# A change to a kernel

A Trainium2 kernel in raw Bass. Each change is traced through the code before it is run; then its result is given, and at the end why.

## The inputs

From the reference program:

~~~python
kernel_name = 'mk_seq_preln_d1_jaxref_r4_5041c6'
~~~

The reference program's inputs, by name, type and shape:

~~~text
L0_attn_x: float32 [8, 1024, 256]
L0_attn_Wq: float32 [256, 256]
L0_attn_bq: float32 [256]
L0_attn_Wk: float32 [256, 256]
L0_attn_bk: float32 [256]
L0_attn_Wv: float32 [256, 512]
L0_attn_bv: float32 [512]
L0_attn_Wg: float32 [256, 512]
L0_attn_bg: float32 [512]
L0_attn_Wo: float32 [512, 256]
L0_attn_bo: float32 [256]
L0_ffn_gate_w: float32 [16, 256]
L0_ffn_gate_b: float32 [16]
L0_ffn_We1: float32 [16, 256, 128]
L0_ffn_be1: float32 [16, 128]
L0_ffn_We2: float32 [16, 128, 256]
L0_ffn_be2: float32 [16, 256]
L0_ffn_We3: float32 [16, 256, 128]
L0_ffn_be3: float32 [16, 128]
L0_ffn_ws1: float32 [256, 256]
L0_ffn_bs1: float32 [256]
L0_ffn_ws2: float32 [256, 256]
L0_ffn_bs2: float32 [256]
L0_ffn_ws3: float32 [256, 256]
L0_ffn_bs3: float32 [256]
~~~

## The kernel

This version passes the check below. Parts that the changes do not touch are left out, as marked.

~~~python
from contextlib import ExitStack
import numpy as np
import concourse.bass as bass
from concourse import mybir
F32 = mybir.dt.float32
BF16 = mybir.dt.bfloat16
I32 = mybir.dt.int32
ALU = mybir.AluOpType
ACT = mybir.ActivationFunctionType
AX = mybir.AxisListType.X
B, S, D = 8, 1024, 256
H, KD, VD = 16, 16, 32
HH = H // 2
VW = VD + 1
E, TOPK, G, TOPK_G, INTER = 16, 2, 4, 2, 128
P = 128
NCH = B * S // P
REG = B * S
NT = B * S * TOPK // P + E
SLOTS = E * REG + E * P
LAST_ROW = SLOTS - P
EPS = 1e-5
BIG = 3.0e38
C_ID, C_CAUSAL, C_BLOCK = 0, 128, 256
C_HEAD = C_BLOCK + HH * VW
C_IOM = C_HEAD + HH
C_LT = C_IOM + E
C_REG = C_LT + G * G
C_PRE = C_REG + E
C_TILE = C_PRE + 128
C_N = C_TILE + NT
def constants():
# ... lines 33 to 45 left out
    rotary = np.concatenate(parts, 1).astype(f)
    floor = (EPS * np.cumsum(np.exp(decay[None, :] * np.arange(S)[:, None]), 0)).astype(f)
    c = np.zeros((P, C_N), f)
    i = np.arange(P)
    c[:, C_ID:C_ID + P] = np.eye(P)
    c[:, C_CAUSAL:C_CAUSAL + P] = i[None, :] >= i[:, None]
    c[:, C_BLOCK:C_BLOCK + HH * VW] = (i[:, None] // KD) == (np.arange(HH * VW)[None, :] // VW)
    c[:, C_HEAD:C_HEAD + HH] = (i[:, None] // KD) == np.arange(HH)[None, :]
    c[:, C_IOM:C_IOM + E] = np.arange(E) - E
    c[:, C_LT:C_LT + G * G] = (np.arange(G)[None, :] < np.arange(G)[:, None]).reshape(-1)
    c[:, C_REG:C_REG + E] = np.arange(E) * REG
    c[:, C_PRE:C_PRE + P] = i[:, None] < i[None, :]
    c[:, C_TILE:C_TILE + NT] = np.arange(NT)
    return rotary, floor, c
def some(n):
    return not isinstance(n, int) or n > 0
def build(nc, x, Wq, bq, Wk, bk, Wv, bv, Wg, bg, Wo, bo, gate_w, gate_b, We1, be1, We2, be2, We3, be3,
          ws1, bs1, ws2, bs2, ws3, bs3, rotary, floor, const, out):
    xn2_rows = nc.dram_tensor("xn2_rows", [B * S, D], F32, kind="Internal").ap()
    slot_token = nc.dram_tensor("slot_token", [SLOTS, 1], I32, kind="Internal").ap()
    y_rows = nc.dram_tensor("y_rows", [NT * P, D], F32, kind="Internal").ap()
    bias_parts = nc.dram_tensor("bias_parts", [3, E + 1, 512], BF16, kind="Internal").ap()
    with ExitStack() as ctx:
        def sb(name, shape, dt=F32, scope=ctx):
            return scope.enter_context(nc.sbuf_tensor(name, shape, dt))
        bank = [ctx.enter_context(nc.psum_tensor(f"bank{i}", [P, 512], F32)) for i in range(4)]
        s_bank = [ctx.enter_context(nc.psum_tensor(f"s_bank{i}", [P, 512], F32)) for i in range(2)]
        o_bank = ctx.enter_context(nc.psum_tensor("o_bank", [P, 2, 512], F32))
        cst = sb("cst", [P, C_N])
        stream = sb("stream", [P, NCH, D])
        w13 = sb("w13", [P, 2, E, 2 * INTER])
        ones_bf = sb("ones_bf", [P, P], BF16)
        base = sb("base", [P, E])
        all_slots = sb("all_slots", [P, NCH // B, 2, B])
        all_w = sb("all_w", [P, NCH // B, 2, B])
        n_tiles = sb("n_tiles", [P, 4, E])
        tile_row = sb("tile_row", [1, NT], I32)
        tile_exp = sb("tile_exp", [1, NT], I32)
        with ExitStack() as first:
            def sa(name, shape, dt=F32):
                return sb(name, shape, dt, first)
            wqk = sa("wqk", [P, 2, 512])
            wv = sa("wv", [P, 2, 512])
            wg = sa("wg", [P, 2, 512])
            wo = sa("wo", [P, 4, D])
            ws13 = sa("ws13", [P, 2, 512])
            ws2_sb = sa("ws2_sb", [P, 2, D])
            gw = sa("gw", [P, 2, E])
            bias_qkv = sa("bias_qkv", [3, 2, 512], BF16)
            gb_bc = sa("gb_bc", [P, E])
            bg_col = sa("bg_col", [P, 4])
            bs_col = sa("bs_col", [P, 4])
            bias_o = sa("bias_o", [3, 512], BF16)
            before_bf = sa("before_bf", [P, P], BF16)
            tab = sa("tab", [P, 2, 2, 512])
            floor_tab = sa("floor_tab", [P, S // P, H])
            vmean = sa("vmean", [P, 2, H])
            vmean_b = sa("vmean_b", [3, H])
            state = sa("state", [P, B, 2, HH * VW])
            xn = sa("xn", [P, D])
            xnT = sa("xnT", [P, 2, P])
            qk = sa("qk", [P, 512])
            qk_cos = sa("qk_cos", [P, 512])
            qk_rot = sa("qk_rot", [P, 512])
            qkT = sa("qkT", [P, 4, P])
            q_split = sa("q_split", [P, 2, HH, P])
            val = sa("val", [P, H, VW])
            gate_silu = sa("gate_silu", [P, 2, 4, P])
            probs = sa("probs", [P, 4, 2, 2, P])
            squares = sa("squares", [P, 2, HH * VW])
            normed = sa("normed", [P, H * VD])
            gated = sa("gated", [P, 4, P])
            kv_new = sa("kv_new", [P, 2, HH * VW])
            stats = sa("stats", [P, 2, 6])
            mean_var = sa("mean_var", [P, 2, 2])
# ... lines 121 to 144 left out
            def sc(name, shape, dt=F32):
                return sb(name, shape, dt, second)
# ... lines 147 to 175 left out
        q = {n: ctx.enter_context(nc.semaphore(n)) for n in names}
        def each(name, n):
            return [ctx.enter_context(nc.semaphore(f"{name}{u}")) for u in range(n)]
# ... lines 179 to 181 left out
        W_DMAS, B_DMAS = 10, 8
# ... lines 183 to 185 left out
        bpart = gate_silu[0:E + 1, :, :, :].rearrange("p a m n -> p (a m n)").bitcast(BF16)[:, 0:3 * 512]\
            .rearrange("p (k n) -> p k n", k=3)
        bias_f = q_split[0:3, 0, :, :].rearrange("p h n -> p (h n)").rearrange("p (a n) -> p a n", a=2)
        bpart3 = gated[0:3, :, :].rearrange("p m n -> p (m n)").bitcast(BF16).rearrange("p (a n) -> p a n", a=1)
        bsum = xn2[0:3, :, :].rearrange("p a n -> p (a n)").bitcast(BF16)
        zeros_i = probs[:, :, :, :, :].rearrange("p g h e s -> p (g h e s)").bitcast(I32)[:, 0:SLOTS // P]
        def alone(eng, count):
            if not isinstance(count, int):
                eng.to_reg(count)
            eng.wait_ge(q["const_in"], 16)
            return count
        COUNTS_AT, SLOTS_AT, SCATTERS_AT = 5, 6, 7
        @blk.sync
        def _(sp):
            sp.dma_start(cst[:, :], const).then_inc(q["const_in"], 16)
            by_pos = x.rearrange("b (c p) d -> c p b d", p=P)
            sp.dma_start(stream[:, 0:B, :], by_pos[0]).then_inc(q["x_in"], 16)
            for dst, src in ((brows[0:E, 0:INTER], be1), (brows[0:E, INTER:D], be3), (brows[0:E, D:512], be2),
                             (brows[E:E + 1, 0:D], bo.rearrange("(a n) -> a n", a=1)),
                             (brows[E:E + 1, D:512], bs2.rearrange("(a n) -> a n", a=1))):
                sp.dma_start(dst, src).then_inc(q["brow_in"], 16)
            kp = "(k p) n -> p k n"
            for dst, src in (
                (wqk[:, :, 0:D], Wq), (wqk[:, :, D:512], Wk), (wv[:, :, :], Wv), (wg[:, :, :], Wg),
                (wo[:, :, :], Wo), (ws13[:, :, 0:D], ws1), (ws13[:, :, D:512], ws3), (ws2_sb[:, :, :], ws2),
            ):
                sp.dma_start(dst, src.rearrange(kp, p=P)).then_inc(q["w_in"], 16)
            for k in range(2):
                sp.dma_start(gw[:, k, :], gate_w[:, k * P:(k + 1) * P].rearrange("e p -> p e"),
                             allow_slow_non_contiguous=True).then_inc(q["w_in"], 16)
            for dst, src in ((bg_col[:, :], bg), (bs_col[:, 0:2], bs1), (bs_col[:, 2:4], bs3)):
                sp.dma_start(dst, src.rearrange("(m p) -> p m", p=P),
                             allow_slow_non_contiguous=True).then_inc(q["b_in"], 16)
            for dst, src in ((bias_f[:, 0, 0:D], bq), (bias_f[:, 0, D:512], bk), (bias_f[:, 1, :], bv)):
                sp.dma_start(dst, src.partition_broadcast(3)).then_inc(q["b_in"], 16)
            sp.dma_start(gb_bc[:, :], gate_b.partition_broadcast(P)).then_inc(q["b_in"], 16)
            sp.dma_start(floor_tab[:, :, :], floor.rearrange("(c p) h -> p c h", p=P)).then_inc(q["b_in"], 16)
            rot = rotary.rearrange("(c p) (a n) -> c p a n", p=P, a=2)
            for c in range(2):
                sp.dma_start(tab[:, c, :, :], rot[c]).then_inc(q["rot_in"], 16)
                sp.wait_ge(q["rot_in"], 16 * (c + 1))
            sp.wait_ge(q["parts_ready"], 1)
            for k in range(3):
                sp.dma_start(bias_parts[k], bpart[:, k, :]).then_inc(q["part_out"], 16)
            sp.wait_ge(q["part_out"], 48)
            sp.dma_start(bias_o[:, :], bias_parts[:, E, :]).then_inc(q["bias_in"], 16)
            sp.wait_ge(q["zeros_ready"], 1)
            sp.dma_start(slot_token.rearrange("(p n) a -> p (n a)", p=P), zeros_i).then_inc(q["zero_in"], 16)
            sp.wait_ge(q["x_in"], 16)
            for c in range(1, S // P):
                sp.dma_start(stream[:, c * B:(c + 1) * B, :], by_pos[c]).then_inc(q["x_in"], 16)
                sp.wait_ge(q["x_in"], 16 * (c + 1))
            for k in range(2):
                sp.dma_start(w13[:, k, :, 0:INTER], We1.rearrange("e (k p) i -> k p e i", p=P)[k]).then_inc(q["expert_in"], 16)
                sp.dma_start(w13[:, k, :, INTER:D], We3.rearrange("e (k p) i -> k p e i", p=P)[k]).then_inc(q["expert_in"], 16)
            def store(t, par):
                sp.wait_ge(q["xn2_ready"], alone(sp, t + 1))
                sp.dma_start(xn2_rows[bass.ds(t * P, P), :], xn2[:, par, :]).then_inc(xn2_stored[par], 16)
            for t in range(B):
                store(t, t % 2)
            with sp.Fori(0, S // P // 2 - 1) as j:
                for par in range(2):
                    sp.wait_ge(q["rot_ready"], alone(sp, (2 * j + par + 1) * B))
                    sp.dma_start(tab[:, par, :, :], rot[bass.ds(2 * j + par + 2, 1)].rearrange("c p a n -> (c p) a n"))\
                        .then_inc(q["rot_in"], 16)
                    for t in range(B):
                        store((2 * j + par + 1) * B + t, t % 2)
            for t in range(NCH - B, NCH):
                store(t, t % 2)
            sp.wait_ge(q["tiles_ready"], 1)
            sp.dma_start(bias_e[:, :, :], bias_parts[:, 0:E, :]).then_inc(q["second_in"], 16)
            sp.dma_start(w2[:, :, :], We2.rearrange("e i d -> i e d")).then_inc(q["second_in"], 16)
            for u in range(4):
                row = sp.value_load(tile_row[0:1, u:u + 1], min_val=0, max_val=LAST_ROW)
                sp.dma_start(tile_id[u][:, :], slot_token[bass.ds(row, P), :]).then_inc(id_in[u], 16)
            with sp.Fori(1, NT // 4) as j:
                for u in range(4):
                    row = sp.value_load(tile_row[0:1, bass.ds(4 * j + u, 1)], min_val=0, max_val=LAST_ROW)
                    sp.wait_ge(row_in[u], alone(sp, 16 * j))
                    sp.dma_start(tile_id[u][:, :], slot_token[bass.ds(row, P), :]).then_inc(id_in[u], 16)
            out_pos = out.rearrange("b (c p) d -> c p b d", p=P)
            for c in range(S // P):
                sp.wait_ge(q["sum_done"], (c + 1) * B)
                sp.dma_start(out_pos[c], stream[:, c * B:(c + 1) * B, :]).then_inc(q["out_done"], 16)
            sp.wait_ge(q["out_done"], 16 * (S // P))
        @blk.tensor
        def _(pe):
            def norm_transpose():
                for k in range(2):
                    tr = pe.transpose(bank[3][:, k * P:(k + 1) * P], xn[:, k * P:(k + 1) * P], ident)
                tr.then_inc(q["xnT_ready"], 1)
            def route_counts(c):
                pe.wait_ge(q["picks_ready"], c + 1)
                at = 272
                pe.matmul(bank[2][:, at:at + B * E], before_bf[:, :], picks_bf[:, :, :], start=True, stop=False)
                for b in range(1, B):
                    pe.matmul(bank[2][:, at + b * E:at + B * E], ones_bf[:, :], picks_bf[:, 0:B - b, :],
                              start=False, stop=(b == B - 1))
                for b in range(B):
                    mm = pe.matmul(bank[2][:, at + B * E:at + (B + 1) * E], ones_bf[:, :], picks_bf[:, b, :],
                                   start=(b == 0), stop=(b == B - 1))
                return mm
            def slot(i, u, counts_of=None, head=True, tail=True):
                t = i - 1
# ... lines 290 to 303 left out
                if tail:
                    if some(t):
                        pe.wait_ge(q["y_taken"], t)
                    pe.wait_ge(q["normed_ready"], t + 1)
                    for m in range(4):
                        tr = pe.transpose(bank[2][:, m * P:(m + 1) * P], normed[:, m * P:(m + 1) * P], ident)
                    tr.then_inc(q["nT_ready"], 1)
                if head:
                    for m in range(4):
                        for k in range(2):
                            mm = pe.matmul(bank[3][:, m * P:(m + 1) * P], wg[:, k, m * P:(m + 1) * P], xnT[:, k, :],
                                           start=(k == 0), stop=(k == 1))
                    mm.then_inc(q["gT_ready"], 1)
                if head:
                    pe.wait_ge(q["v_taken"], i + 1)
# ... lines 319 to 322 left out
                if tail:
# ... lines 324 to 328 left out
                    for k in range(4):
                        pe.matmul(bank[0][:, 0:D], gated[:, k, :], wo[:, k, :], start=(k == 0), stop=False)
                    pe.matmul(bank[0][:, 0:D], ones_bf[0:3, :], bias_o[:, 0:D], start=False, stop=True)\
                        .then_inc(q["wo_ready"], 1)
                if head:
# ... lines 334 to 336 left out
                    pe.wait_ge(q["xn2_ready"], t + 1)
                    for k in range(2):
                        tr = pe.transpose(bank[2][:, k * P:(k + 1) * P], xn2[:, 1 - u % 2, k * P:(k + 1) * P], ident)
                    tr.then_inc(q["xn2T_ready"], 1)
                if head:
                    scores(i, 3)
                    pe.wait_ge(q["state_ready"], i + 1)
                    pe.wait_ge(q["qcopy_ready"], i + 1)
                    if tail:
                        pe.wait_ge(q["gT_taken"], i + 1)
                        pe.wait_ge(q["xn2T_taken"], t + 1)
                    for half in range(2):
                        if tail:
                            for n in range(4 * half, 4 * half + 4):
                                hidden(n, t)
                        pe.matmul(o_bank[:, half, 0:HH * VW], qkT[:, half, :], state[:, u, half, :],
                                  start=True, stop=False)
                        for h in range(HH):
                            if half == 0 and h % 2 == 0:
                                pe.wait_ge(q["s_taken"], 4 * i + 1 + h // 2)
                            mm = pe.matmul(o_bank[:, half, h * VW:(h + 1) * VW], probs[:, h // 2, half, h % 2, :],
                                           val[:, half * HH + h, :], start=False, stop=(h == HH - 1))
                    mm.then_inc(q["o_ready"], 1)
                else:
                    pe.wait_ge(q["xn2T_taken"], t + 1)
                    for n in range(8):
                        hidden(n, t)
                if head:
                    if tail:
                        pe.wait_ge(q["wo_taken"], t + 1)
                    else:
                        pe.wait_ge(q["qk_taken"], i + 1)
                    for half in range(2):
                        if half == 1:
                            pe.wait_ge(q["qcopy_ready"], i + 1)
                        pe.matmul(bank[half][:, 0:HH * VW], qk_rot[:, D + half * P:D + (half + 1) * P],
                                  val[:, half * HH:(half + 1) * HH, :], start=True, stop=True)\
                            .then_inc(q["kv_ready"], 1)
                if tail:
                    pe.wait_ge(q["h3_taken"], t + 1)
                if head and not (isinstance(i, int) and i == NCH - 1):
                    if not tail:
                        pe.wait_ge(q["gT_taken"], i + 1)
                    pe.wait_ge(q["xn_ready"], i + 2)
                    norm_transpose()
                if tail:
                    for k in range(2):
                        pe.matmul(bank[2][:, D:D + E], xn2T[:, k, :], gw[:, k, :], start=(k == 0), stop=(k == 1))
                    for k in range(2):
                        pe.matmul(bank[2][:, 0:D], sh_hT[:, k, :], ws2_sb[:, k, :], start=(k == 0), stop=False)
                    mm = pe.matmul(bank[2][:, 0:D], ones_bf[0:3, :], bias_o[:, D:512], start=False, stop=True)
                    if counts_of is not None:
                        mm = route_counts(counts_of)
                    mm.then_inc(q["y_ready"], 1)
            def scores(i, g):
                if some(4 * i + g - 1):
                    pe.wait_ge(q["s_taken"], 4 * i + g - 1)
                pe.wait_ge(q["qsplit_ready"], 4 * i + g + 1)
                for half in range(2):
                    mm = pe.matmul(s_bank[g % 2][:, half * 256:(half + 1) * 256], qkT[:, 2 + half, :],
                                   q_split[:, half, 2 * g:2 * g + 2, :], start=True, stop=True)
                mm.then_inc(q["s_ready"], 1)
            def hidden(n, t):
                m, k = n // 2, n % 2
                mm = pe.matmul(bank[3][:, m * P:(m + 1) * P], ws13[:, k, m * P:(m + 1) * P], xn2T[:, k, :],
                               start=(k == 0), stop=(k == 1))
                if n == 7:
                    mm.then_inc(q["h13_ready"], 1)
            pe.wait_ge(q["const_in"], 16)
            pe.wait_ge(q["xn_ready"], 1)
            norm_transpose()
            pe.wait_ge(q["w_in"], 16 * W_DMAS)
            pe.wait_ge(q["setup_dve"], 1)
            slot(0, 0, tail=False)
            pe.wait_ge(q["bias_in"], 16)
            for i in range(1, B + 1):
                slot(i, i % B)
            with pe.Fori(1, NCH // B - 1) as c:
                for u in range(1, B + 1):
                    slot(B * c + u, u % B, counts_of=c - 1 if u == COUNTS_AT else None)
            for u in range(1, B + 1):
                slot(NCH - B + u, u % B, counts_of=NCH // B - 2 if u == COUNTS_AT else None, head=u < B)
            pe.wait_ge(q["y_taken"], NCH)
            route_counts(NCH // B - 1).then_inc(q["y_ready"], 1)
            expert = [pe.alloc_register(f"expert{u}") for u in range(4)]
            def expert_of(u):
                return pe.snap(expert[u % 4], min_val=0, max_val=E - 1)
            def step(t, u, turn, stages=(0, 1, 2, 3)):
# ... lines 425 to 432 left out
                if 1 in stages:
# ... lines 434 to 440 left out
                    pe.matmul(bank[2 + 1 - par][:, 0:D], ones_bf[0:3, :],
                              bias_e[:, bass.ds(e, 1), 0:D].rearrange("p e n -> p (e n)"),
                              start=False, stop=True).then_inc(q["t_h_ready"], 1)
                if 0 in stages:
                    at = slice(t, t + 1) if isinstance(t, int) else bass.ds(t, 1)
                    pe.reg_load(expert[u], tile_exp[0:1, at])
                if 2 in stages:
                    pe.wait_ge(q["t_h_taken"], t - 1)
                    if some(t - 3):
                        pe.wait_ge(q["t_ht_taken"], t - 3)
                    pe.transpose(s_bank[par][:, 0:P], tile_h[par][:, :], ident).then_inc(q["t_ht_ready"], 1)
                if 3 in stages:
                    e = expert_of(u - 3)
# ... lines 454 to 458 left out
                    pe.matmul(o_bank[:, 1 - par, 0:D], ones_bf[0:3, :],
                              bias_e[:, bass.ds(e, 1), D:512].rearrange("p e n -> p (e n)"),
                              start=False, stop=True).then_inc(q["t_y_ready"], 1)
            pe.wait_ge(q["expert_in"], 64)
            pe.wait_ge(q["tiles_ready"], 1)
            pe.wait_ge(q["second_in"], 32)
            for t in range(4):
# ... lines 466 to 472 left out
        def _(act):
            def norm_taken(i):
                act.wait_ge(q["xnT_ready"], i + 1)
                act.activation(xnT[:, :, :], bank[3][:, 0:D].rearrange("p (k n) -> p k n", k=2), ACT.Copy)\
                    .then_inc(q["xnT_taken"], 1)
            def slot(i, u, exp_of=None, head=True, tail=True):
                t = i - 1
                if exp_of is not None:
                    act.wait_ge(q["shift_ready"], exp_of + 1)
                    act.activation(r32[:, 1, :, :], r32[:, 0, :, :], ACT.Exp).then_inc(q["exp_ready"], 1)
                if head:
# ... lines 484 to 502 left out
                    for h in range(HH):
                        a = act.activation(q_split[:, :, h, :], qT, ACT.Copy, scale=cst[:, C_HEAD + h:C_HEAD + h + 1])
                        if h % 2:
                            a.then_inc(q["qsplit_ready"], 1)
                    act.activation(qkT[:, 0:2, :], qT, ACT.Copy).then_inc(q["qcopy_ready"], 1)
                if tail:
                    act.wait_ge(q["xn2T_ready"], t + 1)
                    if some(t):
                        act.wait_ge(q["y_ready"], t)
                    act.activation(xn2T[:, :, :], bank[2][:, 0:D].rearrange("p (k n) -> p k n", k=2), ACT.Copy)\
                        .then_inc(q["xn2T_taken"], 1)
# ... lines 514 to 520 left out
                if head:
                    act.wait_ge(q["o_ready"], i + 1)
                    if some(i):
                        act.wait_ge(q["gn_ve_ready"], i)
                    act.activation(squares[:, :, :], o_bank[:, :, 0:HH * VW], ACT.Square).then_inc(q["o_squared"], 1)
                if head and not (isinstance(i, int) and i == NCH - 1):
                    norm_taken(i + 1)
            act.wait_ge(q["b_in"], 16 * B_DMAS)
            norm_taken(0)
            act.wait_ge(q["setup_dve"], 1)
# ... lines 531 to 537 left out
            for u in range(1, B + 1):
                slot(NCH - B + u, u % B, exp_of=NCH // B - 2 if u == 2 else None, head=u < B)
            act.wait_ge(q["shift_ready"], NCH // B)
            act.activation(r32[:, 1, :, :], r32[:, 0, :, :], ACT.Exp).then_inc(q["exp_ready"], 1)
            def step(t, u, turn, stages=(0, 1, 3)):
# ... lines 543 to 555 left out
                if 3 in stages:
                    act.wait_ge(q["t_y_ready"], t - 2)
                    if some(t - 4):
                        act.wait_ge(y_out[1 - par], 16 * stores_before(u, turn))
                    act.activation(tile_y[1 - par][:, :], o_bank[:, 1 - par, 0:D], ACT.Copy).then_inc(q["t_y_taken"], 1)
                    act.wait_ge(q["t_y_taken"], t - 2)
                    act.dma_start(y_rows[bass.ds((t - 3) * P, P), :], tile_y[1 - par][:, :]).then_inc(y_out[1 - par], 16)
            def stores_before(u, turn):
                return 2 * turn + (u - 3) // 2
            act.wait_ge(q["tiles_ready"], 1)
            for t in range(4):
                step(t, t, 0, stages=[s for s in (0, 1, 3) if s <= t])
# ... lines 568 to 573 left out
        def _(dve):
            dve.wait_ge(q["brow_in"], 80)
            n = [0]
            def then(ins):
                n[0] += 1
                ins.then_inc(q["setup_step"], 1)
                dve.wait_ge(q["setup_step"], n[0])
            then(dve.tensor_copy(bpart[:, 0, :], brows))
            then(dve.tensor_tensor(bres, brows, bpart[:, 0, :], ALU.subtract))
            then(dve.tensor_copy(bpart[:, 1, :], bres))
            then(dve.tensor_tensor(brows, bres, bpart[:, 1, :], ALU.subtract))
            dve.tensor_copy(bpart[:, 2, :], brows).then_inc(q["parts_ready"], 1)
            dve.memset(zeros_i, 0).then_inc(q["zeros_ready"], 1)
            def norm_stats(src, w, step_sem, ready, i):
                dve.bn_stats(stats[:, w, :], src).then_inc(step_sem, 1)
                dve.wait_ge(step_sem, alone(dve, 2 * i + 1))
                dve.bn_aggr(mean_var[:, w, :], stats[:, w, :]).then_inc(step_sem, 1)
                dve.wait_ge(step_sem, 2 * i + 2)
                dve.tensor_scalar(var_eps[:, w:w + 1], mean_var[:, w, 1:2], EPS, None, ALU.add).then_inc(ready, 1)
            def row(i):
                return stream[:, i, :] if isinstance(i, int) else \
                    stream[:, bass.ds(i, 1), :].rearrange("p c d -> p (c d)")
            def norm1(i):
                dve.wait_ge(q["rstd1_ready"], i + 1)
                if some(i):
                    dve.wait_ge(q["xnT_ready"], i)
                dve.tensor_scalar(xn[:, :], row(i), mean_var[:, 0, 0:1], rstd[:, 0:1], ALU.subtract, ALU.mult)\
                    .then_inc(q["xn_ready"], 1)
            dve.memset(half_neg[:, :], -0.5).then_inc(q["setup_step"], 1)
            dve.wait_ge(q["x_in"], 16)
            dve.wait_ge(q["setup_step"], 5)
            norm_stats(row(0), 0, q["ln1_step"], q["ve1_ready"], 0)
            norm1(0)
            n[0] = 5
            dve.wait_ge(q["const_in"], 16)
            dve.wait_ge(q["w_in"], 16 * W_DMAS)
            dve.wait_ge(q["b_in"], 16 * B_DMAS)
            for mean, v in ((vmean[:, 0, :], wv[:, 0, :]), (vmean[:, 1, :], wv[:, 1, :]),
                            (vmean_b[:, :], bias_f[:, 1, :])):
                v3 = v.rearrange("p (h d) -> p h d", h=H)
                then(dve.tensor_reduce(mean, v3, AX, ALU.add))
                then(dve.tensor_scalar(mean, mean, 1.0 / VD, None, ALU.mult))
                then(dve.tensor_tensor(v3, v3, mean.unsqueeze(2).broadcast_to(list(v3.shape)), ALU.subtract))
            for k in range(3):
                pick = cst[0:3, C_ID + k:C_ID + k + 1]
                then(dve.tensor_copy(bpart3[:, 0, :], bias_f[:, :, :].rearrange("p a n -> p (a n)")))
                if k == 0:
                    then(dve.tensor_scalar(bsum, bpart3[:, 0, :], pick, None, ALU.mult))
                else:
                    then(dve.scalar_tensor_tensor(bsum, bpart3[:, 0, :], pick, bsum, ALU.mult, ALU.add))
                then(dve.tensor_tensor(bias_f[:, :, :].rearrange("p a n -> p (a n)"),
                                       bias_f[:, :, :].rearrange("p a n -> p (a n)"), bpart3[:, 0, :], ALU.subtract))
            then(dve.tensor_copy(bias_qkv[:, :, :].rearrange("p a n -> p (a n)"), bsum))
            dve.memset(val[:, :, VD:VW], 1.0)
            dve.memset(ones_bf[:, :], 1.0)
            dve.tensor_copy(before_bf[:, :], cst[:, C_PRE:C_PRE + P])
            dve.tensor_copy(base[:, :], cst[:, C_REG:C_REG + E]).then_inc(q["setup_dve"], 1)
            bank3v = bank[3][:, :].rearrange("p (m n) -> p m n", m=4)
            def tab_of(i, a):
                if isinstance(i, int):
                    return tab[:, (i // B) % 2, a, :]
                return tab[:, bass.ds((i // B) % 2, 1), a, :].rearrange("p c n -> p (c n)")
            R_STEPS, SLOT_STEPS = 32, 7
            def slot(i, u, route=None, head=True, tail=True):
                t = i - 1
                last = isinstance(i, int) and i == NCH - 1
                if tail:
                    dve.wait_ge(q["gn_pow_ready"], t + 1)
                    if some(t):
                        dve.wait_ge(q["nT_ready"], t)
                    dve.tensor_tensor(normed[:, :].rearrange("p (a h d) -> p a h d", a=2, h=HH),
                                      o_bank[:, :, 0:HH * VW].rearrange("p a (h w) -> p a h w", w=VW)[:, :, :, 0:VD],
                                      gn_pow[:, :].rearrange("p (a h) -> p a h", a=2).unsqueeze(3)
                                      .broadcast_to([P, 2, HH, VD]), ALU.mult).then_inc(q["normed_ready"], 1)
                if head:
                    dve.wait_ge(q["rot_in"], 16 * (i // B) + 16)
# ... lines 650 to 685 left out
                if tail:
# ... lines 687 to 689 left out
                    dve.tensor_scalar(xn2[:, 1 - u % 2, :], row(t), mean_var[:, 1, 0:1], rstd[:, 1:2],
                                      ALU.subtract, ALU.mult).then_inc(q["xn2_ready"], 1)
                if head:
                    for g in range(2, 4):
                        mask(i, g)
                if tail:
                    dve.wait_ge(q["h1_taken"], t + 1)
                    if some(t):
                        dve.wait_ge(q["y_ready"], t)
                    for k in range(2):
                        h = dve.scalar_tensor_tensor(sh_hT[:, k, :], bank3v[:, 2 + k, :], bs_col[:, 2 + k:3 + k],
# ... lines 701 to 706 left out
                if head:
# ... lines 708 to 717 left out
                    dve.wait_ge(q["state_ready"], i + B)
                    for half in range(2):
                        dve.wait_ge(q["kv_ready"], 2 * i + half + 1)
                        dve.tensor_tensor(kv_new[:, half, :], bank[half][:, 0:HH * VW], block, ALU.mult)\
                            .then_inc(q["kv_taken"], 1)
                if tail:
                    dve.wait_ge(q["y_ready"], t + 1)
                    if route is not None and u == 1:
                        dve.wait_ge(q["shift_ready"], route + 1)
                    dve.tensor_copy(lg[:, (u - 1) % B, :], bank[2][:, D:D + E])
                    y = dve.tensor_tensor(row(t), bank[2][:, 0:D], row(t), ALU.add)
                    if route is not None and u == COUNTS_AT:
                        take_counts(route)
                    else:
                        y.then_inc(q["y_taken"], 1)
            def floor_of(i):
                if isinstance(i, int):
                    return floor_tab[:, i // B, :]
                return floor_tab[:, bass.ds(i // B, 1), :].rearrange("p c h -> p (c h)")
            def mask(i, g):
                dve.wait_ge(q["s_ready"], 4 * i + g + 1)
                if g == 0 and some(i):
                    dve.wait_ge(q["o_ready"], i)
                dve.tensor_tensor(probs[:, g, :, :, :].rearrange("p h e s -> p (h e) s"),
                                  s_bank[g % 2][:, :].rearrange("p (h s) -> p h s", h=4),
                                  causal.unsqueeze(1).broadcast_to([P, 4, P]), ALU.mult).then_inc(q["s_taken"], 1)
            def wide(v):
                return v.unsqueeze(2).broadcast_to([P, B, E])
            def flat(v):
                return v.rearrange("p c g -> p (c g)")
            FIRST_STEP = (0, 1, 9, 17, 24)
            def pick_experts(c, part):
                m = [FIRST_STEP[part]]
                def nxt(ins):
                    m[0] += 1
                    ins.then_inc(q["route_step"], 1)
                    dve.wait_ge(q["route_step"], R_STEPS * c + m[0])
                by_e = cst[:, C_IOM:C_IOM + E].unsqueeze(1).broadcast_to([P, B, E])
                in_groups = "p c (g e) -> p (c g) e"
                soft, score, left, left2, tmp = (r32[:, k, :, :] for k in (2, 3, 4, 5, 0))
                sg, lg4 = score.rearrange(in_groups, g=G), left.rearrange(in_groups, g=G)
                def pick_best(pick, v):
                    nxt(dve.tensor_reduce(r1[:, 3, :], v, AX, ALU.max))
                    nxt(dve.tensor_tensor(tmp, v, wide(r1[:, 3, :]), ALU.is_equal))
                    nxt(dve.tensor_tensor(tmp, tmp, by_e, ALU.mult))
                    nxt(dve.tensor_reduce(r1[:, 4, :], tmp, AX, ALU.min))
                    nxt(dve.tensor_tensor(pick[:, :, :], by_e, wide(r1[:, 4, :]), ALU.is_equal))
                if part == 0:
                    dve.wait_ge(q["y_taken"], B * c + B)
                    nxt(dve.tensor_reduce(r1[:, 0, :], lg[:, :, :], AX, ALU.max))
                    dve.tensor_tensor(r32[:, 0, :, :], lg[:, :, :], wide(r1[:, 0, :]), ALU.subtract)\
                        .then_inc(q["shift_ready"], 1)
                elif part == 1:
                    dve.wait_ge(q["exp_ready"], c + 1)
                    nxt(dve.tensor_reduce(r1[:, 1, :], r32[:, 1, :, :], AX, ALU.add))
                    nxt(dve.reciprocal(r1[:, 2, :], r1[:, 1, :]))
                    nxt(dve.tensor_tensor(soft, r32[:, 1, :, :], wide(r1[:, 2, :]), ALU.mult))
                    nxt(dve.tensor_tensor(score, soft, gb_bc[:, :].unsqueeze(1).broadcast_to([P, B, E]), ALU.add))
                    high = r16[:, 0:2, :, :].rearrange("p a c g -> p (a c g)").rearrange("p (n e) -> p n e", e=2)
                    low = r16[:, 2:4, :, :].rearrange("p a c g -> p (a c g)").rearrange("p (n e) -> p n e", e=2)
# ... lines 778 to 813 left out
            def slot_next(c, k, ins):
                ins.then_inc(q["slot_step"], 1)
                dve.wait_ge(q["slot_step"], SLOT_STEPS * c + k)
            def take_counts(c):
                slot_next(c, 1, dve.tensor_tensor(
                    r32[:, 0, :, :], bank[2][:, 272:272 + B * E].rearrange("p (c e) -> p c e", c=B),
                    base[:, :].unsqueeze(1).broadcast_to([P, B, E]), ALU.add))
                dve.tensor_tensor(base[:, :], bank[2][:, 272 + B * E:272 + (B + 1) * E], base[:, :], ALU.add)\
                    .then_inc(q["y_taken"], 1)
            def slots_of(c):
                for k, pick in ((0, pick1), (1, pick2)):
                    slot_next(c, 2 + 2 * k, dve.tensor_tensor(r32[:, 1, :, :], r32[:, 0, :, :], pick[:, :, :], ALU.mult))
                    slot_next(c, 3 + 2 * k, dve.tensor_reduce(slot_f[:, k, :], r32[:, 1, :, :], AX, ALU.add))
                if some(c):
                    dve.wait_ge(q["scattered"], 32 * B * c)
                slot_next(c, 6, dve.tensor_copy(slot_i[:, :, :], slot_f[:, :, :]))
                slot_next(c, 7, dve.tensor_scalar(token_i[:, :], token_i[:, :], float(B * P), None, ALU.add))
                at = all_slots[:, c, :, :] if isinstance(c, int) else \
                    all_slots[:, bass.ds(c, 1), :, :].rearrange("p n k c -> p (n k) c")
                dve.tensor_copy(at, slot_f[:, :, :]).then_inc(q["slots_ready"], 1)
# ... lines 834 to 845 left out
            for part in range(5):
                pick_experts(NCH // B - 1, part)
            dve.wait_ge(q["y_ready"], NCH + 1)
            take_counts(NCH // B - 1)
            slots_of(NCH // B - 1)
            n[0] = 0
            def tile_next(ins):
                n[0] += 1
                ins.then_inc(q["tile_step"], 1)
                dve.wait_ge(q["tile_step"], n[0])
            nt = n_tiles
            dve.wait_ge(q["y_taken"], NCH + 1)
            tile_next(dve.tensor_tensor(nt[:, 0, :], base[:, :], cst[:, C_REG:C_REG + E], ALU.subtract))
            tile_next(dve.tensor_scalar(nt[:, 0, :], nt[:, 0, :], float(P - 1), None, ALU.add))
# ... lines 860 to 875 left out
            tile_next(dve.tensor_copy(tile_row[:, :], tile_e[:, 2, :]))
            dve.wait_ge(q["scattered"], 32 * NCH)
            for par in range(2):
                dve.wait_ge(xn2_stored[par], 16 * (NCH // 2))
            dve.tensor_scalar(tile_exp[:, :], tile_e[:, 0, :], float(E - 1), None, ALU.min).then_inc(q["tiles_ready"], 1)
            tile_next(dve.tensor_scalar(nt[:, 3, :], nt[:, 1, :], float(P), -float(REG), ALU.mult, ALU.add))
            slots = all_slots[:, :, :, :].rearrange("p n k c -> p (n k c)")
            dve.tensor_copy(slot_sum[:, :], slots).then_inc(q["row_step"], 1)
            def shrink(e):
                limit, less = (cst[:, C_REG + e:C_REG + e + 1], nt[:, 3, e - 1:e]) if isinstance(e, int) else \
                    (cst[:, bass.ds(C_REG + e, 1)], nt[:, 3, bass.ds(e - 1, 1)])
                dve.tensor_scalar(slot_shift[:, :], slots, limit, less, ALU.is_ge, ALU.mult).then_inc(q["row_step"], 1)
                dve.wait_ge(q["row_step"], 2 * e)
                dve.tensor_tensor(slot_sum[:, :], slot_shift[:, :], slot_sum[:, :], ALU.add).then_inc(q["row_step"], 1)
            def step(t, u, turn, stages=(1, 2)):
# ... lines 891 to 897 left out
                if 2 in stages:
                    dve.wait_ge(q["t_ht_ready"], t - 1)
                    if some(t - 3):
                        dve.wait_ge(q["t_y_ready"], t - 3)
                    dve.tensor_copy(tile_hT[par][:, :], s_bank[par][:, 0:P]).then_inc(q["t_ht_taken"], 1)
            for t in range(4):
                step(t, t, 0, stages=[s for s in (1, 2) if s <= t])
# ... lines 905 to 928 left out
            def indices(c):
                at = slot_sum[:, c * 2 * B:(c + 1) * 2 * B] if isinstance(c, int) else \
                    slot_sum[:, bass.ds(c * 2 * B, 2 * B)]
                dve.tensor_copy(idx[:, :, :].rearrange("p k b -> p (k b)"), at).then_inc(q["idx_ready"], 1)
# ... lines 933 to 941 left out
        def _(pool):
# ... lines 943 to 945 left out
            def rstd_of(w, ready):
                pool.tensor_tensor(rstd[:, w:w + 1], var_eps[:, w:w + 1], half_neg[:, 0:1], ALU.pow).then_inc(ready, 1)
            def tab_of(i, a):
                if isinstance(i, int):
                    return tab[:, (i // B) % 2, a, :]
                return tab[:, bass.ds((i // B) % 2, 1), a, :].rearrange("p c n -> p (c n)")
            def slot(i, u, scatter_of=None, head=True, tail=True):
                t = i - 1
                last = isinstance(i, int) and i == NCH - 1
# ... lines 955 to 973 left out
                if head:
                    pool.wait_ge(q["gn_ve_ready"], i + 1)
                    if some(i):
                        pool.wait_ge(q["normed_ready"], i)
                    pool.tensor_tensor(gn_pow[:, :], gn[:, 2, :], half_neg[:, :], ALU.pow)\
                        .then_inc(q["gn_pow_ready"], 1)
# ... lines 980 to 983 left out
            def scatter(c, b):
                pool.wait_ge(q["slots_ready"], alone(pool, c + 1))
                for k in range(2):
                    pool.indirect_dma_start(
                        out=slot_token, out_offset=bass.IndirectOffsetOnAxis(ap=slot_i[:, k, b:b + 1], axis=0),
                        in_=token_i[:, b:b + 1], in_offset=None).then_inc(q["scattered"], 16)
# ... lines 990 to 1002 left out
            def gather(t, u, turn):
                pool.wait_ge(id_in[u], alone(pool, 16 * turn + 16))
                if some(t - 3):
                    pool.wait_ge(q["t_x_ready"], alone(pool, t - 3))
                pool.indirect_dma_start(
                    out=tile_x[u][:, :], out_offset=None, in_=xn2_rows,
                    in_offset=bass.IndirectOffsetOnAxis(ap=tile_id[u][:, 0:1], axis=0)).then_inc(row_in[u], 16)
            pool.wait_ge(q["tiles_ready"], 1)
            for t in range(4):
                gather(t, t, 0)
# ... lines 1013 to 1017 left out
            def gather_chunk(c, b, turn):
                pool.wait_ge(q["idx_ready"], alone(pool, c + 1))
                if some(turn) or b >= 4:
                    pool.wait_ge(q["sum_done"], alone(pool, B * c + b - 3))
                for k in range(2):
                    pool.indirect_dma_start(
                        out=picked[b % 4][:, k, :], out_offset=None, in_=y_rows,
                        in_offset=bass.IndirectOffsetOnAxis(ap=idx[:, k, b:b + 1], axis=0))\
                        .then_inc(picked_in[b % 4], 16)
# ... lines 1027 to 1031 left out
_INS = ["L0_attn_x", "L0_attn_Wq", "L0_attn_bq", "L0_attn_Wk", "L0_attn_bk", "L0_attn_Wv", "L0_attn_bv", "L0_attn_Wg",
# ... lines 1033 to 1035 left out
def kernel(**inputs):
# ... lines 1037 to 1042 left out
    def give(name, a):
        arrays[name] = a
        args.append(nc.dram_tensor(name, a.shape, _mybir.dt.from_np(a.dtype), kind="ExternalInput").ap())
# ... lines 1046 to 1049 left out
    out = nc.dram_tensor("out_0_dram", (B, S, D), F32, kind="ExternalOutput").ap()
# ... lines 1051 to 1054 left out
~~~

## The check

Each version is built for the chip and then run in the instruction-level simulator with its race detector on. The run must end, and the outputs must be finite and agree with the reference within bounds. A version can fail by a data race, a semaphore race, a deadlock, NaN or inf, wrong values, a read of memory that it has not written, or a refusal by the build. The simulator fills memory that was never written with NaN and refuses most reads of bytes that still belong to an earlier tile.

## Change 1, to the kernel above

~~~diff
--- before.py
+++ after.py
@@ -71,6 +71,7 @@
         bank = [ctx.enter_context(nc.psum_tensor(f"bank{i}", [P, 512], F32)) for i in range(4)]
         s_bank = [ctx.enter_context(nc.psum_tensor(f"s_bank{i}", [P, 512], F32)) for i in range(2)]
         o_bank = ctx.enter_context(nc.psum_tensor("o_bank", [P, 2, 512], F32))
+        score_bank = [s_bank[0][:, :], s_bank[1][:, :], o_bank[:, 0, :], o_bank[:, 1, :]]
         cst = sb("cst", [P, C_N])
         stream = sb("stream", [P, NCH, D])
         w13 = sb("w13", [P, 2, E, 2 * INTER])
@@ -92,16 +93,16 @@
             ws2_sb = sa("ws2_sb", [P, 2, D])
             gw = sa("gw", [P, 2, E])
             bias_qkv = sa("bias_qkv", [3, 2, 512], BF16)
-            gb_bc = sa("gb_bc", [P, E])
             bg_col = sa("bg_col", [P, 4])
             bs_col = sa("bs_col", [P, 4])
             bias_o = sa("bias_o", [3, 512], BF16)
-            before_bf = sa("before_bf", [P, P], BF16)
             tab = sa("tab", [P, 2, 2, 512])
             floor_tab = sa("floor_tab", [P, S // P, H])
             vmean = sa("vmean", [P, 2, H])
             vmean_b = sa("vmean_b", [3, H])
             state = sa("state", [P, B, 2, HH * VW])
+            gb_bc = sa("gb_bc", [P, E])
+            before_bf = sa("before_bf", [P, P], BF16)
             xn = sa("xn", [P, D])
             xnT = sa("xnT", [P, 2, P])
             qk = sa("qk", [P, 512])
@@ -204,6 +205,13 @@
                              (brows[E:E + 1, 0:D], bo.rearrange("(a n) -> a n", a=1)),
                              (brows[E:E + 1, D:512], bs2.rearrange("(a n) -> a n", a=1))):
                 sp.dma_start(dst, src).then_inc(q["brow_in"], 16)
+            for dst, src in ((bg_col[:, :], bg), (bs_col[:, 0:2], bs1), (bs_col[:, 2:4], bs3)):
+                sp.dma_start(dst, src.rearrange("(m p) -> p m", p=P),
+                             allow_slow_non_contiguous=True).then_inc(q["b_in"], 16)
+            for dst, src in ((bias_f[:, 0, 0:D], bq), (bias_f[:, 0, D:512], bk), (bias_f[:, 1, :], bv)):
+                sp.dma_start(dst, src.partition_broadcast(3)).then_inc(q["b_in"], 16)
+            sp.dma_start(gb_bc[:, :], gate_b.partition_broadcast(P)).then_inc(q["b_in"], 16)
+            sp.dma_start(floor_tab[:, :, :], floor.rearrange("(c p) h -> p c h", p=P)).then_inc(q["b_in"], 16)
             kp = "(k p) n -> p k n"
             for dst, src in (
                 (wqk[:, :, 0:D], Wq), (wqk[:, :, D:512], Wk), (wv[:, :, :], Wv), (wg[:, :, :], Wg),
@@ -213,13 +221,6 @@
             for k in range(2):
                 sp.dma_start(gw[:, k, :], gate_w[:, k * P:(k + 1) * P].rearrange("e p -> p e"),
                              allow_slow_non_contiguous=True).then_inc(q["w_in"], 16)
-            for dst, src in ((bg_col[:, :], bg), (bs_col[:, 0:2], bs1), (bs_col[:, 2:4], bs3)):
-                sp.dma_start(dst, src.rearrange("(m p) -> p m", p=P),
-                             allow_slow_non_contiguous=True).then_inc(q["b_in"], 16)
-            for dst, src in ((bias_f[:, 0, 0:D], bq), (bias_f[:, 0, D:512], bk), (bias_f[:, 1, :], bv)):
-                sp.dma_start(dst, src.partition_broadcast(3)).then_inc(q["b_in"], 16)
-            sp.dma_start(gb_bc[:, :], gate_b.partition_broadcast(P)).then_inc(q["b_in"], 16)
-            sp.dma_start(floor_tab[:, :, :], floor.rearrange("(c p) h -> p c h", p=P)).then_inc(q["b_in"], 16)
             rot = rotary.rearrange("(c p) (a n) -> c p a n", p=P, a=2)
             for c in range(2):
                 sp.dma_start(tab[:, c, :, :], rot[c]).then_inc(q["rot_in"], 16)
@@ -252,9 +253,10 @@
                         store((2 * j + par + 1) * B + t, t % 2)
             for t in range(NCH - B, NCH):
                 store(t, t % 2)
-            sp.wait_ge(q["tiles_ready"], 1)
+            sp.wait_ge(q["y_ready"], NCH)
             sp.dma_start(bias_e[:, :, :], bias_parts[:, 0:E, :]).then_inc(q["second_in"], 16)
             sp.dma_start(w2[:, :, :], We2.rearrange("e i d -> i e d")).then_inc(q["second_in"], 16)
+            sp.wait_ge(q["tiles_ready"], 1)
             for u in range(4):
                 row = sp.value_load(tile_row[0:1, u:u + 1], min_val=0, max_val=LAST_ROW)
                 sp.dma_start(tile_id[u][:, :], slot_token[bass.ds(row, P), :]).then_inc(id_in[u], 16)
@@ -349,11 +351,12 @@
                         if tail:
                             for n in range(4 * half, 4 * half + 4):
                                 hidden(n, t)
+                        pe.wait_ge(q["s_taken"], 4 * i + 3 + half)
                         pe.matmul(o_bank[:, half, 0:HH * VW], qkT[:, half, :], state[:, u, half, :],
                                   start=True, stop=False)
                         for h in range(HH):
-                            if half == 0 and h % 2 == 0:
-                                pe.wait_ge(q["s_taken"], 4 * i + 1 + h // 2)
+                            if half == 0 and h == HH - 2:
+                                pe.wait_ge(q["s_taken"], 4 * i + 4)
                             mm = pe.matmul(o_bank[:, half, h * VW:(h + 1) * VW], probs[:, h // 2, half, h % 2, :],
                                            val[:, half * HH + h, :], start=False, stop=(h == HH - 1))
                     mm.then_inc(q["o_ready"], 1)
@@ -389,11 +392,13 @@
                         mm = route_counts(counts_of)
                     mm.then_inc(q["y_ready"], 1)
             def scores(i, g):
-                if some(4 * i + g - 1):
-                    pe.wait_ge(q["s_taken"], 4 * i + g - 1)
+                if g < 2 and some(i):
+                    pe.wait_ge(q["s_taken"], 4 * i - 2 + g)
+                elif some(i):
+                    pe.wait_ge(q["normed_ready"], i)
                 pe.wait_ge(q["qsplit_ready"], 4 * i + g + 1)
                 for half in range(2):
-                    mm = pe.matmul(s_bank[g % 2][:, half * 256:(half + 1) * 256], qkT[:, 2 + half, :],
+                    mm = pe.matmul(score_bank[g][:, half * 256:(half + 1) * 256], qkT[:, 2 + half, :],
                                    q_split[:, half, 2 * g:2 * g + 2, :], start=True, stop=True)
                 mm.then_inc(q["s_ready"], 1)
             def hidden(n, t):
@@ -606,14 +611,13 @@
             norm1(0)
             n[0] = 5
             dve.wait_ge(q["const_in"], 16)
-            dve.wait_ge(q["w_in"], 16 * W_DMAS)
             dve.wait_ge(q["b_in"], 16 * B_DMAS)
-            for mean, v in ((vmean[:, 0, :], wv[:, 0, :]), (vmean[:, 1, :], wv[:, 1, :]),
-                            (vmean_b[:, :], bias_f[:, 1, :])):
+            def centre(mean, v):
                 v3 = v.rearrange("p (h d) -> p h d", h=H)
                 then(dve.tensor_reduce(mean, v3, AX, ALU.add))
                 then(dve.tensor_scalar(mean, mean, 1.0 / VD, None, ALU.mult))
                 then(dve.tensor_tensor(v3, v3, mean.unsqueeze(2).broadcast_to(list(v3.shape)), ALU.subtract))
+            centre(vmean_b[:, :], bias_f[:, 1, :])
             for k in range(3):
                 pick = cst[0:3, C_ID + k:C_ID + k + 1]
                 then(dve.tensor_copy(bpart3[:, 0, :], bias_f[:, :, :].rearrange("p a n -> p (a n)")))
@@ -621,9 +625,14 @@
                     then(dve.tensor_scalar(bsum, bpart3[:, 0, :], pick, None, ALU.mult))
                 else:
                     then(dve.scalar_tensor_tensor(bsum, bpart3[:, 0, :], pick, bsum, ALU.mult, ALU.add))
-                then(dve.tensor_tensor(bias_f[:, :, :].rearrange("p a n -> p (a n)"),
-                                       bias_f[:, :, :].rearrange("p a n -> p (a n)"), bpart3[:, 0, :], ALU.subtract))
+                if k < 2:
+                    then(dve.tensor_tensor(bias_f[:, :, :].rearrange("p a n -> p (a n)"),
+                                           bias_f[:, :, :].rearrange("p a n -> p (a n)"), bpart3[:, 0, :],
+                                           ALU.subtract))
             then(dve.tensor_copy(bias_qkv[:, :, :].rearrange("p a n -> p (a n)"), bsum))
+            dve.wait_ge(q["w_in"], 16 * W_DMAS)
+            for k in range(2):
+                centre(vmean[:, k, :], wv[:, k, :])
             dve.memset(val[:, :, VD:VW], 1.0)
             dve.memset(ones_bf[:, :], 1.0)
             dve.tensor_copy(before_bf[:, :], cst[:, C_PRE:C_PRE + P])
@@ -739,7 +748,7 @@
                 if g == 0 and some(i):
                     dve.wait_ge(q["o_ready"], i)
                 dve.tensor_tensor(probs[:, g, :, :, :].rearrange("p h e s -> p (h e) s"),
-                                  s_bank[g % 2][:, :].rearrange("p (h s) -> p h s", h=4),
+                                  score_bank[g].rearrange("p (h s) -> p h s", h=4),
                                   causal.unsqueeze(1).broadcast_to([P, 4, P]), ALU.mult).then_inc(q["s_taken"], 1)
             def wide(v):
                 return v.unsqueeze(2).broadcast_to([P, B, E])
~~~

### Trace

1. Hunks in order.
 - `score_bank` names four PSUM banks: `s_bank[0]`, `s_bank[1]` and the two halves of `o_bank`.
 - `gb_bc` and `before_bf` move behind `state` in the `first` scope.
 - Eight `b_in` DMAs move ahead of the `w_in` DMAs on sync.
 - The loads of `bias_e` and `w2` wait for `y_ready >= NCH`; `tiles_ready` is now waited for after them.
 - The PE output loop waits for `s_taken` 4i+3+half before each state matmul, and 4i+4 at h=6 of half 0.
 - `scores` waits for `s_taken` 4i-2+g (g<2) or `normed_ready` i (g>=2), and writes `score_bank[g]`.
 - DVE setup: bias centring comes first, the last residual subtract goes, and `w_in` is awaited later.
 - `mask` reads `score_bank[g]`.

2. Shapes. `o_bank` is `[P, 2, 512]` F32, so each half is 2048 B, one whole bank. `score_bank[g][:, half*256:(half+1)*256]` takes 2 heads x 128 = 256 columns, and `mask` rearranges 512 columns as 4 x 128. PE writes PSUM; DVE reads one PSUM input, with `causal` as the other operand. Both uses are legal.

3. Can scores(i,0) or (i,1) overwrite unread scores? `mask` increments once per group in order, so mask(i,g) brings `s_taken` to 4i+g+1. The previous reader of `s_bank[g]` is mask(i-1,g), value 4i-3+g. The wait is 4i-2+g, one more than needed. At i=1, g=0 needs 1 and waits 2; g=1 needs 2 and waits 3. At i=63 they need 249 and 250 and wait 250 and 251. Those counts come from slot i-1, whose output loop already waited for 4(i-1)+4 = 4i, so the added strength cannot block.

4. Can scores(i,2) or (i,3) overwrite outputs of i-1 still in `o_bank`? The readers are ACT's `Square` and DVE's `normed` multiply. The latter increments `normed_ready` to t+1 = i, exactly the new wait. DVE waited on `gn_pow_ready`, Pool computes `gn_pow` after `gn_ve_ready`, and the group norm consumes `squares`; the lines between `o_squared` and `gn_ve_ready` are left out. Direct order for the last DVE read comes from `pe.wait_ge(q["normed_ready"], i)`. ACT's square of i-1 also precedes, in ACT's FIFO, its `q_split` copies of slot i, whose `qsplit_ready` 4i+g+1 PE awaits. Both readers are covered. At i=0 nothing precedes, and `some(i)` skips the wait.

5. Does the output matmul clobber unread scores? Half 0 starts after `s_taken` 4i+3, which is mask(i,2), reader of `o_bank` half 0. Half 1 starts after 4i+4, mask(i,3), reader of half 1. For i=0 the values are 3 and 4. While PE writes half 0, DVE may read half 1: different banks, which the Trainium skill's PSUM page says do not collide.

6. Are `probs` ready without the removed waits? h=0..5 use groups 0, 1, 2, covered by 4i+3. h=6,7 of half 0 use group 3, covered by `if half == 0 and h == HH - 2` with 4i+4. All of half 1 follows 4i+4. The `start=True` state matmul still clears the bits of its bank, so old score data is overwritten in the 264 columns used. Columns 264..511 keep scores, but readers slice `0:HH * VW`.

7. Is there a cycle? DVE's normed(i-1) opens its slot i and needs `gn_pow_ready` i and `nT_ready` i-1, both from earlier work. Scores(i,2) may therefore wait for it wherever it sits in PE's slot (partly left out). DVE does masks 2 and 3 after `xn2`, before waiting on `h1_taken`; PE needs 4i+3 after only hidden 0..3, and no DVE step before mask 3 needs hidden 4..7. The old loop already waited for 4i+4 at h=6. No cycle appears.

8. `q_split` is overwritten by ACT for the next chunk, in a slot whose lines are partly left out. Scores still increment `s_ready` per group and `o_ready` follows all of them, so PE's signals keep their meaning.

9. Early load: does `y_ready` = NCH mean the early part of `first` is dead? Tails run for i = 1..64, one increment each, giving 64; the final `route_counts` gives 65. The 64th sits on the last matmul, the one after the `gw` and `ws2_sb` reads and using `bias_o`; the Trainium skill's TensorE page says matmuls complete in program order. DVE's and ACT's reads of `tab`, `bs_col` and `wv` precede signals that PE consumed in the last tail. Sync's `rot_in` loads of `tab` were consumed long before.

10. What is still read after 64? Among others, `before_bf` in the last `route_counts`, `gb_bc` in `pick_experts`, and routing work buffers. Bytes ahead of `gb_bc`: wqk, wv, wg, wo, ws13 20480; ws2 2048; gw 128; bias_qkv 2048; columns 64 with padding; bias_o 1024; tab 8192; floor_tab 512; vmean 192; state 16896; total 51584. `bias_e` is 16 x 512 x 2 = 16384 and `w2`, if F32, 16 x 256 x 4 = 16384: 32768 together. The declaration order of `second` is left out; if these lead it, they end inside `tab`, well short of `gb_bc`. In the old order both moved buffers lay under them, so the relocation fits.

11. Could `state` be touched late, were the pair placed further up? Not by Pool: its remaining updates precede its rstd for the last `xn2`, which PE awaited. PE waits `second_in` 32 before the expert steps, so no reader comes early. `bias_parts` was complete at `part_out` 48.

12. Sync itself: after its last `store` it waits for 64, which needs nothing later from sync. `value_load` of `tile_row` still follows `tiles_ready`. No hang.

13. Setup. `b_in` gets 3+3+1+1 = 8 DMAs = `B_DMAS`. No sync wait lay between the old and new positions, so moving them creates no new concurrency with the `brows` work. `centre(vmean_b, bias_f)` follows the `b_in` wait; `centre(vmean[:, k, :], wv[:, k, :])` follows `w_in`; PE uses centred `wv` after `setup_dve`. The dropped k=2 subtract wrote `bias_f`, which nothing printed reads afterwards. `then` counts from `n[0]`, so one fewer increment stays consistent, and `setup_dve` remains on the last instruction.

14. Weighing. No fault is met in the printed lines. The riskiest access is the early DMA into the overlaid scope, closed by `sp.wait_ge(q["y_ready"], NCH)` with the move of `gb_bc` and `before_bf`, leaving only the unseen placement in `second`. The reuse of `o_bank` is closed by the `normed_ready` and 4i+3+half waits. The forecast is that the version passes.

Verdict before the run: it passes the check (chance of passing: 86 in 100).

### Result

The version passed the check.

## Why change 1 passed

A near version failed with a data race:

~~~text
RaceCondition: Single-core race (core 0)
READ(gb_bc) without proper synchronization with prior op WRITE(bias_e) that updates second_in to 16, but this READ only waited on second_in >= 0. The prior op is SDMA packets on HWDGE queue of SP (qSPDynamicHW) engines 0,1,2 (#110 on engine 0).
Prior Instruction I-366 :  SP DMACopy wait:S[y_ready]>=64 out=[dt.bfloat16@bias_e_set:[[8192, 3], [1, 8192]]] in=[dt.bfloat16@bias_parts_set:[[8704, 3], [1, 8192]]] queue=qSPDynamicHW mode=Copy oob_is_err=True cce_op=AluOpType.bypass single_packet=False ant_dge_precooked=True  update:S[second_in]+=16
[cut]
~~~

From that version to this one:

~~~diff
--- before.py
+++ after.py
@@ -94,9 +94,7 @@
             gw = sa("gw", [P, 2, E])
             bias_qkv = sa("bias_qkv", [3, 2, 512], BF16)
-            gb_bc = sa("gb_bc", [P, E])
             bg_col = sa("bg_col", [P, 4])
             bs_col = sa("bs_col", [P, 4])
             bias_o = sa("bias_o", [3, 512], BF16)
-            before_bf = sa("before_bf", [P, P], BF16)
             tab = sa("tab", [P, 2, 2, 512])
             floor_tab = sa("floor_tab", [P, S // P, H])
@@ -104,4 +102,6 @@
             vmean_b = sa("vmean_b", [3, H])
             state = sa("state", [P, B, 2, HH * VW])
+            gb_bc = sa("gb_bc", [P, E])
+            before_bf = sa("before_bf", [P, P], BF16)
             xn = sa("xn", [P, D])
             xnT = sa("xnT", [P, 2, P])
~~~

The change could most easily have broken at the early load. `sp.wait_ge(q["y_ready"], NCH)` lets `bias_e` and `w2` land in memory shared with the `first` scope while the last chunk is still being routed. `pick_experts(NCH // B - 1, part)` still adds `gb_bc`, and the last `route_counts` still multiplies by `before_bf`.

What keeps this right is declaring `gb_bc` and `before_bf` after `state`. Counted from the scope's start, `gb_bc` moves from byte 24704 to byte 51584, while `bias_e` and `w2` together take 32768 bytes if `w2` is F32.

The near version kept the early load but had the two buffers at their old places. Its message shows this: `WRITE(bias_e)` issued after `wait:S[y_ready]>=64`, and `READ(gb_bc)` that had waited on `second_in` only to 0. The reader is likely the `score` add.

Before the change, `sp.wait_ge(q["tiles_ready"], 1)` protected the same addresses. The deciding rule, that an overlaid write needs an order with the last read, comes from the code and the message.

The shared `o_bank` is kept by `pe.wait_ge(q["normed_ready"], i)` and `pe.wait_ge(q["s_taken"], 4 * i + 3 + half)`.

The trace in hindsight. The forecast was right. Steps 9 and 10 decided it: 64 increments precede the load, and the two buffers read later lie at 51584 and above.

Step 10 rests on an unseen order in `second`. The message fits `w2` first and `bias_e` likely at 16384 to 32768, which covers the old 24704; `bias_e` at the start would end at 16384 and miss it. Step 11 rests on unseen Pool lines, and steps 4, 7 and 8 partly on left-out slot lines. The pass settles those doubts for the simulator; the chip was not run. The message confirms the overlay for `gb_bc`; for `before_bf` no run shows it.

To carry over. When a load into overlaid memory is moved ahead of a later semaphore, list every buffer of the old scope still read after the new wait, and compare its byte range with the load's destination.
